# A change to a kernel

A Trainium2 kernel in Tile for eight cores. Each change is traced through the code before it is run; then its result is given, and at the end why.

## The inputs

From the reference program:

~~~python
kernel_name = 'mk_macaron_d2_jaxref_r8_be6ae6'
~~~

The reference program's inputs, by name, type and shape, before any split over the cores:

~~~text
L0_attn_x: bfloat16 [16, 512, 128]
L0_attn_WQ: bfloat16 [128, 128]
L0_attn_WK: bfloat16 [128, 128]
L0_attn_WV: bfloat16 [128, 128]
L0_ffn_Wg: bfloat16 [128, 8]
L0_ffn_bg: bfloat16 [8]
L0_ffn_W1: bfloat16 [8, 128, 512]
L0_ffn_b1: bfloat16 [8, 512]
L0_ffn_W2: bfloat16 [8, 512, 128]
L0_ffn_b2: bfloat16 [8, 128]
L1_attn_W_in: bfloat16 [512, 128]
L1_attn_conv_w1: bfloat16 [256, 4]
L1_attn_conv_b1: bfloat16 [256]
L1_attn_conv_w2: bfloat16 [256, 4]
L1_attn_conv_b2: bfloat16 [256]
L1_attn_conv_gates: bfloat16 [2]
L1_attn_W_x: bfloat16 [96, 256]
L1_attn_W_dt: bfloat16 [256, 64]
L1_attn_b_dt: bfloat16 [256]
L1_attn_A_log: bfloat16 [256, 16]
L1_attn_D_param: bfloat16 [256]
L1_attn_W_out: bfloat16 [128, 256]
L1_ffn_gate_w: bfloat16 [128, 8]
L1_ffn_w1: bfloat16 [8, 128, 512]
L1_ffn_b1: bfloat16 [8, 512]
L1_ffn_w2: bfloat16 [8, 512, 128]
L1_ffn_b2: bfloat16 [8, 128]
L1_ffn_gamma: bfloat16 [128]
L1_ffn_beta: bfloat16 [128]
~~~

## The kernel

This version passes the check below. Parts that the changes do not touch are left out, as marked.

~~~python
import concourse.bass as bass
import concourse.tile as tile
from concourse import mybir
from concourse.masks import make_identity
A = mybir.AluOpType
F = mybir.ActivationFunctionType
AX = mybir.AxisListType
BF = mybir.dt.bfloat16
FH = mybir.dt.float16
F32 = mybir.dt.float32
I32 = mybir.dt.int32
U32 = mybir.dt.uint32
CAP = 2458.0
EPS = 1e-5
NEG = -1.0e30
ALL = [list(range(8))]
def input_shard_spec():
    return {"L0_attn_x": (("core_a", "core_b", "hbm"), None, None)}
def kernel(tc, ins, outs):
    from contextlib import ExitStack
    nc = tc.nc
    V, S, G, PE, SP = nc.vector, nc.scalar, nc.gpsimd, nc.tensor, nc.sync
    out = outs[0]
    es = ExitStack()
    with es:
        cst = es.enter_context(tc.sbuf_pool(name="cst", bufs=1))
        wk = es.enter_context(tc.sbuf_pool(name="wk", bufs=2))
        w1p = es.enter_context(tc.sbuf_pool(name="w1p", bufs=1))
        htp = es.enter_context(tc.sbuf_pool(name="htp", bufs=6))
        f2p = es.enter_context(tc.sbuf_pool(name="f2p", bufs=4))
        hp = es.enter_context(tc.sbuf_pool(name="hp", bufs=3))
# ... lines 32 to 35 left out
        yp = es.enter_context(tc.psum_pool(name="yp", bufs=2))
        ap_ = es.enter_context(tc.psum_pool(name="ac", bufs=2))
        mp = es.enter_context(tc.psum_pool(name="mp", bufs=2))
        dram = es.enter_context(tc.tile_pool(name="dr", bufs=1, space=bass.MemoryType.DRAM))
        pid = V.partition_id()
        xin = ins["L0_attn_x"]
        xb = [w1p.tile([128, 4, 128], BF, name=f"xk0{h}") for h in range(2)]
        for h in range(2):
            SP.dma_start(out=xb[h][:], in_=xin[h, :, :].rearrange("(p j) d -> p j d", j=4))
        def load(name, shape, ap, dt=BF):
            t = cst.tile(shape, dt, name=name)
            SP.dma_start(out=t[:], in_=ap)
            return t
# ... lines 49 to 54 left out
        def load_moe(i, pre, w1, b1, w2, b2):
            W1[i] = cst.tile([128, 8, 512], BF, name=f"W1_{i}")
            W2[i] = cst.tile([128, 8, 4, 128], BF, name=f"W2_{i}")
            b1b[i] = load(f"b1b{i}", [128, 8, 4], ins[b1][:, :].rearrange("e (p c) -> p e c", c=4))
            b2r[i] = cst.tile([32, 4, 128], BF, name=f"b2r{i}")
            G.memset(b2r[i][:], 0.0)
            for q in range(4):
                SP.dma_start(out=W1[i][:, 2 * q : 2 * q + 2, :], in_=ins[w1][2 * q : 2 * q + 2, :, :].rearrange("e d f -> d e f"))
                SP.dma_start(out=W2[i][:, 2 * q : 2 * q + 2, :, :], in_=ins[w2][2 * q : 2 * q + 2, :, :].rearrange("e (p c) d -> p e c d", c=4))
            for j in range(4):
                SP.dma_start(out=b2r[i][8 * j : 8 * j + 8, j, :], in_=ins[b2][:, :])
        load_moe(0, "L0", "L0_ffn_W1", "L0_ffn_b1", "L0_ffn_W2", "L0_ffn_b2")
        WQ = load("WQ", [128, 128], ins["L0_attn_WQ"][:, :])
        WK = load("WK", [128, 128], ins["L0_attn_WK"][:, :])
        WV = load("WV", [128, 128], ins["L0_attn_WV"][:, :])
# ... lines 70 to 83 left out
        idf = cst.tile([128, 128], F32, name="idf")
        make_identity(nc, idf[:])
        idb = cst.tile([128, 128], BF, name="idb")
        idh = cst.tile([128, 128], FH, name="idh")
        G.tensor_copy(out=idb[:], in_=idf[:])
        G.tensor_copy(out=idh[:], in_=idf[:])
        onesb = cst.tile([128, 128], BF, name="onesb")
        G.memset(onesb[:], 1.0)
        U = cst.tile([128, 128], BF, name="U")
        G.affine_select(out=U[:], in_=onesb[:], pattern=[[1, 128]], compare_op=A.is_gt, fill=0.0, base=0, channel_multiplier=-1)
        cmask = cst.tile([128, 128], BF, name="cmask")
        G.memset(cmask[:], 0.0)
        G.affine_select(out=cmask[:], in_=cmask[:], pattern=[[-1, 128]], compare_op=A.is_ge, fill=NEG, base=0, channel_multiplier=1)
        iota8 = cst.tile([128, 8], F32, name="iota8")
        G.iota(iota8[:], pattern=[[1, 8]], base=0, channel_multiplier=0, allow_small_or_imprecise_dtypes=True)
        rtab = cst.tile([128, 16], F32, name="rtab")
        G.memset(rtab[:, 0:8], 1.0)
        G.memset(rtab[:, 8:16], 0.0)
        rlt = cst.tile([128, 8], F32, name="rlt")
        V.tensor_copy(out=rlt[:], in_=rtab[:, bass.ds(8 - pid, 8)])
        def tof(src, shape, name):
            t = cst.tile(shape, F32, name=name)
            G.tensor_copy(out=t[:], in_=src[:])
            return t
# ... lines 108 to 112 left out
        x = [cst.tile([128, 4, 128], F32, name=f"x{h}") for h in range(2)]
        for h in range(2):
            G.tensor_copy(out=x[h][:], in_=xb[h][:])
        def rsqrt(v, n):
            y = wk.tile([128, n], F32, name="rs_y")
            t = wk.tile([128, n], F32, name="rs_t")
            V.tensor_scalar(out=y[:].bitcast(I32), in0=v[:].bitcast(I32), scalar1=1, scalar2=None, op0=A.arith_shift_right)
            V.tensor_scalar(out=y[:].bitcast(I32), in0=y[:].bitcast(I32), scalar1=-1.0, scalar2=float(0x5F3759DF), op0=A.mult, op1=A.add)
            for _ in range(2):
                V.scalar_tensor_tensor(out=t[:], in0=y[:], scalar=-0.5, in1=y[:], op0=A.mult, op1=A.mult)
                V.tensor_tensor(out=t[:], in0=t[:], in1=v[:], op=A.mult)
                V.scalar_tensor_tensor(out=y[:], in0=t[:], scalar=1.5, in1=y[:], op0=A.add, op1=A.mult)
            return y
        epsq = cst.tile([128, 2], F32, name="epsq")
        G.memset(epsq[:, 0:1], EPS)
        G.memset(epsq[:, 1:2], EPS * EPS)
        def ln(h, dt, double=False, act=False, src=None, nact=False):
            src = x[h] if src is None else src
            st = wk.tile([128, 4, 6], F32, name="ln_st")
            mv = wk.tile([128, 4, 2], F32, name="ln_mv")
            for j in range(4):
                V.bn_stats(out=st[:, j, :], in_=src[:, j, :])
            for j in range(4):
                V.bn_aggr(out=mv[:, j, :], in_=st[:, j, :])
            yield
            n = 8 if double else 4
            if act:
                r = wk.tile([128, n], F32, name="ln_ra")
                lv = wk.tile([128, n], F32, name="ln_lv")
# ... lines 142 to 145 left out
            else:
                ve = wk.tile([128, n], F32, name=f"ln_ve{n}")
# ... lines 148 to 152 left out
            xn = f2p.tile([128, 4, 128], F32, name="f2k") if dt == F32 else wk.tile([128, 4, 128], dt, name="xnh")
            if nact:
                nb = wk.tile([128, 4], F32, name="ln_nb")
# ... lines 156 to 161 left out
            if double:
                ca = wk.tile([128, 4], F32, name="ln_ca")
                cbv = wk.tile([128, 4], F32, name="ln_cb")
# ... lines 165 to 171 left out
        def residual(h, res, eng):
            ca, cbv = res
            for j in range(4):
                eng.tensor_scalar(out=x[h][:, j, :], in0=x[h][:, j, :], scalar1=ca[:, j : j + 1], scalar2=cbv[:, j : j + 1], op0=A.mult, op1=A.add)
        def route(h, xf, i):
            ps = mp.tile([128, 4, 8], F32, name="mps")
            for j in range(4):
                PE.matmul(ps[:, j, :], lhsT=xf[:, j * 128 : (j + 1) * 128], rhs=Wg[i][:], start=True, stop=True)
            yield
            lg = wk.tile([128, 4, 8], F32, name="lg")
            if i == 0:
                V.tensor_tensor(out=lg[:], in0=ps[:], in1=bg0[:].unsqueeze(1).to_broadcast([128, 4, 8]), op=A.add)
            else:
                V.tensor_copy(out=lg[:], in_=ps[:])
            mx = wk.tile([128, 4, 8], F32, name="mx")
            mi = wk.tile([128, 4, 8], U32, name="mi")
            for j in range(4):
                V.max(out=mx[:, j, :], in_=lg[:, j, :])
                V.max_index(out=mi[:, j, :], in_max=mx[:, j, :], in_values=lg[:, j, :])
            yield
            idx = wk.tile([128, 4, 2], F32, name="idx")
            V.tensor_copy(out=idx[:], in_=mi[:, :, 0:2])
            oh = wk.tile([128, 4, 2, 8], BF, name=f"oh{h}")
            for k in range(2):
                V.tensor_tensor(out=oh[:, :, k, :], in0=iota8[:].unsqueeze(1).to_broadcast([128, 4, 8]), in1=idx[:, :, k : k + 1].to_broadcast([128, 4, 8]), op=A.is_equal)
            df = wk.tile([128, 4], F32, name=f"df{h}")
            V.tensor_tensor(out=df[:], in0=mx[:, :, 0], in1=mx[:, :, 1], op=A.subtract)
            yield
            return oh, df
        def halfgates(th):
            g = wk.tile([128, 4, 2], F32, name="g")
            V.tensor_scalar(out=g[:, :, 0], in0=th[:], scalar1=0.25, scalar2=0.25, op0=A.mult, op1=A.add)
            V.tensor_scalar(out=g[:, :, 1], in0=th[:], scalar1=-0.25, scalar2=0.25, op0=A.mult, op1=A.add)
            return g
        def gates(oh, g, h):
            w = wk.tile([128, 4, 8], F32, name=f"w{h}")
            t = wk.tile([128, 4, 8], F32, name="wt")
            V.tensor_tensor(out=w[:], in0=oh[:, :, 0, :], in1=g[:, :, 0:1].to_broadcast([128, 4, 8]), op=A.mult)
            V.tensor_tensor(out=t[:], in0=oh[:, :, 1, :], in1=g[:, :, 1:2].to_broadcast([128, 4, 8]), op=A.mult)
            V.tensor_tensor(out=w[:], in0=w[:], in1=t[:], op=A.add)
            return w
        def gatesT(w, h):
            ps = mp.tile([32, 128], F32, name="mps")
            PE.transpose(ps[:], w[:].rearrange("p j e -> p (j e)"), idf[:])
            wT = wk.tile([32, 128], FH, name=f"wT{h}")
            V.tensor_copy(out=wT[:], in_=ps[:])
            return wT
        def capacity(ohs):
            cps = mp.tile([128, 16], F32, name="mps")
            n = 0
            for h in range(2):
                for j in range(4):
                    PE.matmul(cps[:], lhsT=onesb[:], rhs=ohs[h][:, j, :, :], start=(n == 0), stop=(n == 7))
                    n += 1
            mine = wk.tile([128, 16], F32, name="cmine")
            V.tensor_copy(out=mine[:], in_=cps[:])
            every = wk.tile([128, 8, 16], F32, name="cevery")
            with tc.collective(replica_groups=ALL, shared_outs=[every[:]], sems=1) as cc:
                (recv,) = cc.sems
                inc = cc.remote_dma_broadcast_einops(every[:], mine[:], remote_sem=recv, repeat="R p f -> S p R f")
                cc.wait_inc(recv, 16, acquire=[every[:]])
            pos = []
            for h in range(2):
                pps = mp.tile([128, 4, 16], F32, name="mps")
                seq = []
                for jj in range(4):
                    seq.append((pps[:], U, ohs[h][:, jj, :, :].rearrange("p k e -> p (k e)").unsqueeze(1).to_broadcast([128, 4, 16])))
                if h == 1:
                    for jj in range(4):
                        seq.append((pps[:], onesb, ohs[0][:, jj, :, :].rearrange("p k e -> p (k e)").unsqueeze(1).to_broadcast([128, 4, 16])))
                for jj in range(3):
                    seq.append((pps[:, jj + 1 :, :], idb, ohs[h][:, jj, :, :].rearrange("p k e -> p (k e)").unsqueeze(1).to_broadcast([128, 3 - jj, 16])))
                for q, (o, l, r) in enumerate(seq):
                    PE.matmul(o, lhsT=l[:], rhs=r, start=(q == 0), stop=(q == len(seq) - 1), skip_group_check=True)
                ph = wk.tile([128, 4, 16], F32, name=f"pos{h}")
                V.tensor_copy(out=ph[:], in_=pps[:])
                pos.append(ph)
            em = wk.tile([128, 8, 16], F32, name="em")
            V.tensor_tensor(out=em[:], in0=every[:], in1=rlt[:].unsqueeze(2).to_broadcast([128, 8, 16]), op=A.mult)
            base = wk.tile([128, 16], F32, name="base")
            V.reduce_sum(out=base[:], in_=em[:].rearrange("p r k -> p k r"), axis=AX.X)
            tot = wk.tile([128, 8], F32, name="tot")
            V.reduce_sum(out=tot[:], in_=every[:, :, 0:8].rearrange("p r k -> p k r"), axis=AX.X)
            V.tensor_tensor(out=base[:, 8:16], in0=base[:, 8:16], in1=tot[:], op=A.add)
            thr = wk.tile([128, 16], F32, name="thr")
            V.tensor_scalar(out=thr[:], in0=base[:], scalar1=-1.0, scalar2=CAP, op0=A.mult, op1=A.add)
            res = []
            for h in range(2):
                kp = wk.tile([128, 4, 16], F32, name="kp")
                V.tensor_tensor(out=kp[:], in0=pos[h][:], in1=thr[:].unsqueeze(1).to_broadcast([128, 4, 16]), op=A.is_lt)
                o2 = wk.tile([128, 4, 2, 8], F32, name=f"ohk{h}")
                V.tensor_tensor(out=o2[:].rearrange("p j k e -> p j (k e)"), in0=kp[:], in1=ohs[h][:].rearrange("p j k e -> p j (k e)"), op=A.mult)
                res.append(o2)
            return res
        class Moe:
            def __init__(self, i, h, pool=True, wide=0, yact=False):
                self.yact = yact
                self.i, self.h, self.pool, self.wide = i, h, pool, wide
                self.out = None
                self.hT = {}
                self.acc = None
                self.pend, self.ypend = [], []
                self.w = None
                self.done1 = self.done2 = 0
                self.last8 = False
            def prep(self, act=False, lnact=False, src=None, nact=False):
                h, i = self.h, self.i
                self.xT = wk.tile([128, 512], FH, name=f"xT{h}")
                xn, res = yield from ln(h, F32, double=(i == 1), act=lnact, src=src, nact=nact)
                ps = mp.tile([128, 512], F32, name="mps")
                for j in range(4):
                    PE.transpose(ps[:, j * 128 : (j + 1) * 128], xn[:, j, :], idf[:])
                yield
                self.xf = xf = f2p.tile([128, 512], F32, name="f2k")
                if act:
                    if i == 1:
                        S.activation(self.xT[:], ps[:], F.Identity, scale=gaf[:, 0:1], bias=bef[:, 0:1])
                    else:
                        S.copy(self.xT[:], ps[:])
                if nact:
                    S.activation(xf[:], ps[:], F.Identity, scale=gaf[:, 0:1], bias=bef[:, 0:1])
                elif i == 1:
                    V.tensor_scalar(out=xf[:], in0=ps[:], scalar1=gaf[:, 0:1], scalar2=bef[:, 0:1], op0=A.mult, op1=A.add)
                else:
                    V.tensor_copy(out=xf[:], in_=ps[:])
                if not act:
                    V.tensor_copy(out=self.xT[:], in_=xf[:])
                if res is not None:
                    residual(h, res, V if not act else G)
                yield
            def route(self):
                self.oh, self.df = yield from route(self.h, self.xf, self.i)
            def th(self):
                self.t = wk.tile([128, 4], F32, name="th")
                S.activation(self.t[:], self.df[:], F.Tanh, scale=0.5)
            def gate(self, oh=None):
                self.w = gates(self.oh if oh is None else oh, halfgates(self.t), self.h)
            def mm1(self, e, c0, c1):
                i = self.i
                if c0 == 0:
                    if self.wide == 2:
                        t = w1p.tile([128, 4, 512], FH, name=f"{'BC'[e // 4]}b{e % 4}")
                        self.hT[e] = [t[:, 0:2, :], t[:, 2:4, :]]
                    elif self.wide == 1 and e >= 6:
                        self.hT[e] = [dap.tile([128, 2, 512], FH, name="dA")[:] for _ in range(2)]
                    else:
                        t = htp.tile([128, 4, 512], FH, name="hT")
                        self.hT[e] = [t[:, 0:2, :], t[:, 2:4, :]]
                hT = self.hT[e]
                for c in range(c0, c1):
                    ps = mm.tile([128, 512], F32, name="mm1")
                    PE.matmul(ps[:], lhsT=W1[i][:, e, c::4], rhs=self.xT[:], start=True, stop=True)
                    S.activation(hT[c // 2][:, c % 2, :], ps[:], F.Gelu if i == 1 else F.Gelu_apprx_tanh, bias=b1[i][:, e, c : c + 1])
            def mm2(self, e, j0, j1):
                i, h = self.i, self.h
                hT = self.hT[e]
                if j0 == 0:
                    if self.w is None and len(self.ypend) >= 2:
                        self.y = ap_.tile([128, 4, 128], F32, name="acc")
                    else:
                        self.y = yp.tile([128, 4, 128], F32, name="y")
                y = self.y
                for j in range(j0, j1):
                    for c in range(4):
                        PE.matmul(y[:, j, :], lhsT=hT[c // 2][:, c % 2, j * 128 : (j + 1) * 128], rhs=W2[i][:, e, c, :], start=(c == 0), stop=(c == 3))
                if j1 == 4:
                    del self.hT[e]
                    self.ypend.append((e, y))
            def gate_y(self):
                while self.ypend and self.w is not None:
                    e, y = self.ypend.pop(0)
                    if self.last8 and e == 3:
                        self.wT = gatesT(self.w, self.h)
                    if self.last8 and e == 4:
                        self.acc = ap_.tile([128, 4, 128], F32, name="acc")
                        PE.matmul(self.acc[:], lhsT=self.wT[:], rhs=b2r[self.i][:], start=True, stop=True)
                    if self.last8 and e >= 5:
                        if e == 5:
                            self.open_rest()
                        for j in range(4):
                            self.add_direct(e, y, j)
                        continue
                    yg = ygp.tile([128, 4, 128], FH, name="yg")
                    if self.yact:
                        for j in range(4):
                            S.activation(yg[:, j, :], y[:, j, :], F.Copy, scale=self.w[:, j, e : e + 1])
                    else:
                        V.tensor_tensor(out=yg[:], in0=y[:], in1=self.w[:, :, e : e + 1].to_broadcast([128, 4, 128]), op=A.mult)
                    self.pend.append((e, yg))
                    if e == (5 if self.pool else 2):
                        self.wT = gatesT(self.w, self.h)
                    if self.ypend:
                        self.flush()
            def flush(self):
                while self.pend:
                    e, yg = self.pend.pop(0)
                    first = 6 if self.pool else 0
                    if e < first:
                        self.last = G.tensor_tensor(out=x[self.h][:], in0=x[self.h][:], in1=yg[:], op=A.add)
                        continue
                    if e == first:
                        self.acc = ap_.tile([128, 4, 128], F32, name="acc")
                    PE.matmul(self.acc[:], lhsT=idh[:], rhs=yg[:], start=(e == first), stop=(e == 7), skip_group_check=True)
                    if e == 6:
                        PE.matmul(self.acc[:], lhsT=self.wT[:], rhs=b2r[self.i][:], start=False, stop=False, skip_group_check=True)
            def open_rest(self):
                self.flush()
                self.rest = f2p.tile([128, 4, 128], F32, name="f2k")
                V.tensor_tensor(out=self.rest[:], in0=x[self.h][:], in1=self.acc[:], op=A.add)
            def add_direct(self, e, y, j):
                o = self.rest[:, j, :] if e < 7 else self.out[j // 2][:, (j % 2) * 128 : (j % 2) * 128 + 128]
                V.scalar_tensor_tensor(out=o, in0=y[:, j, :], scalar=self.w[:, j, e : e + 1], in1=self.rest[:, j, :], op0=A.mult, op1=A.add)
            def finish(self):
                self.gate_y()
                self.flush()
                if self.out is None:
                    V.tensor_tensor(out=x[self.h][:], in0=x[self.h][:], in1=self.acc[:], op=A.add)
                else:
                    for u in range(2):
                        V.tensor_tensor(out=self.out[u][:].rearrange("p (j d) -> p j d", j=2), in0=x[self.h][:, 2 * u : 2 * u + 2, :], in1=self.acc[:, 2 * u : 2 * u + 2, :], op=A.add)
        fifo = []
        cur = [None]
        def half1(m):
            e, k = m.done1 // 2, m.done1 % 2
            m.mm1(e, 2 * k, 2 * k + 2)
            m.done1 += 1
            fifo.append((m, e, k))
        def pick(m, pri, early, only=False):
            cand = fifo if cur[0] is None else [t for t in fifo if t[0] is cur[0]]
            if cur[0] is None and pri is not None:
                cand = [t for t in fifo if t[0] is pri] + [t for t in fifo if t[0] is not pri and not only]
            seen = set()
            for t in cand:
                q, e, k = t
                if id(q) in seen:
                    continue
                seen.add(id(q))
                if (q.w is None and not early) or (q.w is None and k == 0 and len(q.ypend) >= (4 if q.pool else 3)) or q.done1 < 2 * e + 2 or (q is m and q.done1 == 2 * e + 2):
                    if pri is None:
                        return None
                    continue
                fifo.remove(t)
                cur[0] = q if k == 0 else None
                return t
            return None
        def tick(m=None, side=None, n=1, fast=False, lagj=0, pri=None, early=False, only=False):
            first, second = [], []
            if m is not None and m.done1 < 16:
                e, k = m.done1 // 2, m.done1 % 2
                first = [(e, 2 * k), (e, 2 * k + 1)]
                m.done1 += 1
            for _ in range(2 if (len(fifo) > (3 if fast else 4) or m is None) else 1):
                t = pick(m, pri, early, only)
                if t is None:
                    break
                second += [(t[0], t[1], 2 * t[2]), (t[0], t[1], 2 * t[2] + 1)]
            if first:
                fifo.append((m, first[0][0], first[0][1] // 2))
            per = (len(second) + 1) // 2 if first else len(second)
            for u in range(2):
                if first:
                    m.mm1(first[u][0], first[u][1], first[u][1] + 1)
                for q, e, j in second[u * per : (u + 1) * per]:
                    q.mm2(e, j, j + 1)
                    if j == lagj:
                        q.gate_y()
                    if j == max(lagj + 1, 3 if m is not None else 1):
                        q.flush()
                    if j == 3 and e == 7:
                        q.finish()
            if side is not None:
                for _ in range(n):
                    next(side, None)
        def settle(q):
            while cur[0] is q:
                _, e, k = pick(None, None, False)
                q.mm2(e, 2 * k, 2 * k + 2)
            q.gate_y()
            q.flush()
        def drain(m, side=None, n=1):
            while any(q is m for q, _, _ in fifo):
                tick(None, side, n)
        C, vaug, pT = {}, [], []
        def setup_attn():
            mps_ = mp.tile([128, 128], F32, name="mps")
            PE.matmul(mps_[:], lhsT=WQ[:], rhs=WK[:], start=True, stop=True)
            Mqk = C['Mqk'] = cst.tile([128, 128], FH, name="Mqk")
            V.tensor_copy(out=Mqk[:], in_=mps_[:])
            wtp = mp.tile([128, 128], BF, name="mps")
            PE.transpose(wtp[:], WV[:], idb[:])
            WVT = C['WVT'] = cst.tile([128, 128], BF, name="WVT")
            V.tensor_copy(out=WVT[:], in_=wtp[:])
            vaug[:] = [cst.tile([128, 4, 130], FH, name="vaug")] * 2
            pT[:] = [cst.tile([128, 4, 512], FH, name="pT")] * 2
            G.memset(vaug[0][:], 1.0)
            G.memset(pT[0][:], 0.0)
        def xT_nat(h, name, act=False):
            xn, _ = yield from ln(h, FH)
            ps = mp.tile([128, 512], FH, name="mps")
            for j in range(4):
                PE.transpose(ps[:, j * 128 : (j + 1) * 128], xn[:, j, :], idh[:])
            yield
            xT = wk.tile([128, 512], FH, name=name)
            o, i = xT[:].rearrange("d (p j) -> d j p", j=4), ps[:].rearrange("d (j p) -> d j p", j=4)
            if act:
                S.copy(o, i)
            else:
                V.tensor_copy(out=o, in_=i)
            return xT
        def attn_a(h, st):
            xT = yield from xT_nat(h, "xTn")
            qps = mp.tile([128, 512], F32, name="mps")
            PE.matmul(qps[:], lhsT=C["Mqk"][:], rhs=xT[:], start=True, stop=True)
            qT = hp.tile([128, 512], FH, name="hs")
            V.tensor_scalar(out=qT[:], in0=qps[:], scalar1=float(128.0**-0.5), scalar2=None, op0=A.mult)
            yield
            nm = wk.tile([128, 4], F32, name="snm")
            m4 = wk.tile([128, 4], F32, name="sm")
            st["ss"], st["nm"] = [], nm
            for i in range(4):
                n = (i + 1) * 128
                sp_ = mp.tile([128, 512], F32, name="mps")
                PE.matmul(sp_[:, 0:n], lhsT=qT[:, i * 128 : n], rhs=xT[:, 0:n], start=True, stop=False, skip_group_check=True)
                PE.matmul(sp_[:, i * 128 : n], lhsT=idb[:], rhs=cmask[:], start=False, stop=True, skip_group_check=True)
                z = hp.tile([128, 512], BF, name="db")
                V.tensor_scalar(out=z[:, 0:n], in0=sp_[:, 0:n], scalar1=0.0, scalar2=NEG, op0=A.is_equal, op1=A.mult)
                s = f2p.tile([128, 512], F32, name="f2k")
                V.tensor_tensor_reduce(out=s[:, 0:n], in0=sp_[:, 0:n], in1=z[:, 0:n], scale=1.0, scalar=-3.0e38, op0=A.add, op1=A.max, accum_out=m4[:, i : i + 1])
                G.tensor_scalar(out=nm[:, i : i + 1], in0=m4[:, i : i + 1], scalar1=-1.0, scalar2=None, op0=A.mult)
                st["ss"].append(s)
                yield
            vps = mp.tile([128, 4, 128], F32, name="mps")
# ... lines 504 to 507 left out
        def attn_b(h, st):
            ps = []
            for i in range(4):
                n = (i + 1) * 128
                p = dap.tile([128, 512], FH, name="dA")
                S.activation(p[:, 0:n], st["ss"][i][:, 0:n], F.Exp, bias=st["nm"][:, i : i + 1])
                ps.append(p)
            yield
            for i in range(4):
                n = (i + 1) * 128
                p = ps[i]
                tp = mp.tile([128, 4, 128], FH, name="mps")
                for tb in range(i + 1):
                    PE.transpose(tp[:, tb, :], p[:, tb * 128 : (tb + 1) * 128], idh[:])
                V.tensor_copy(out=pT[h][:, 0 : i + 1, i * 128 : n], in_=tp[:, 0 : i + 1, :])
                yield
            for jj in range(2):
                ops = mp.tile([128, 2, 130], F32, name="mps")
                for j2 in range(2):
                    j = jj * 2 + j2
                    for tb in range(4):
                        PE.matmul(ops[:, j2, 0:129], lhsT=pT[h][:, tb, j::4], rhs=vaug[h][:, tb, 0:129], start=(tb == 0), stop=(tb == 3))
                ri = wk.tile([128, 2], F32, name="ri")
                V.reciprocal(out=ri[:], in_=ops[:, :, 128])
                for j2 in range(2):
                    j = jj * 2 + j2
                    V.scalar_tensor_tensor(out=x[h][:, j, :], in0=ops[:, j2, 0:128], scalar=ri[:, j2 : j2 + 1], in1=x[h][:, j, :], op0=A.mult, op1=A.add)
                yield
        def setup_mamba():
# ... lines 537 to 541 left out
            dg = cst.tile([128, 2, 2, 4, 128], BF, name="dg")
# ... lines 543 to 546 left out
            dD = cst.tile([128, 2, 128], BF, name="dD")
# ... lines 548 to 550 left out
            WinT = cst.tile([128, 4, 128], BF, name="WinT")
            tp = mp.tile([128, 4, 128], BF, name="mps")
# ... lines 553 to 555 left out
            WxT = cst.tile([128, 2, 96], BF, name="WxT")
            tp = mp.tile([128, 2, 96], BF, name="mps")
# ... lines 558 to 560 left out
            WdtT = cst.tile([64, 2, 128], BF, name="WdtT")
            tp = mp.tile([64, 2, 128], BF, name="mps")
# ... lines 563 to 565 left out
            WoT = cst.tile([128, 2, 128], BF, name="WoT")
            tp = mp.tile([128, 2, 128], BF, name="mps")
# ... lines 568 to 571 left out
            An = cst.tile([128, 2, 16], F32, name="An")
# ... lines 573 to 575 left out
            gm = cst.tile([128, 2], F32, name="gm")
            gmx = cst.tile([128, 1], F32, name="gmx")
# ... lines 578 to 580 left out
            gs = cst.tile([128, 1], F32, name="gs")
# ... lines 582 to 585 left out
            Wxg = cst.tile([128, 2, 2, 96], FH, name="Wxg")
# ... lines 587 to 589 left out
            dgm = cst.tile([128, 2, 128], FH, name="dgm")
# ... lines 591 to 593 left out
            r["xpad"] = [[cst.tile([128, 518], FH, name=f"xpad{h}{c}") for c in range(2)] for h in range(2)]
# ... lines 595 to 598 left out
        bcd = [dram.tile([32, 512], FH, name=f"bcd{h}") for h in range(2)]
        def evac(act, o, i):
            if act:
                S.copy(o, i)
            else:
                V.tensor_copy(out=o, in_=i)
        def mamba_1(h, r, m, act=False):
            m["xT"] = yield from xT_nat(h, "xTn", act)
            yield
            for c in range(2):
                ps = mp.tile([128, 512], F32, name="mps")
                PE.matmul(ps[:], lhsT=r["WinT"][:, c, :], rhs=m["xT"][:], start=True, stop=True)
                evac(act or c == 0, r["xpad"][h][c][:, 6:518], ps[:])
            yield
        def mamba_2(h, r, m, act=False):
            m["xc"], m["zs"], m["xk"] = [], [], []
            for c in range(2):
                xk = []
                for k in range(2):
                    ps = mp.tile([128, 512], F32, name="mps")
# ... lines 619 to 621 left out
                    t = w1p.tile([128, 512], FH, name=f"xk{k}{c}")
# ... lines 623 to 628 left out
            def zproj(c):
                ps = mp.tile([128, 512], F32, name="mps")
                PE.matmul(ps[:], lhsT=r["WinT"][:, 2 + c, :], rhs=m["xT"][:], start=True, stop=True)
                z = wk.tile([128, 512], FH, name=f"zs{c}")
                S.activation(z[:], ps[:], F.Silu)
                m["zs"].append(z)
            zproj(0)
            ps = mp.tile([96, 512], F32, name="mps")
            for q in range(4):
                PE.matmul(ps[:], lhsT=r["Wxg"][:, q % 2, q // 2, :], rhs=m["xk"][q // 2][q % 2][:], start=(q == 0), stop=(q == 3))
            bc = w1p.tile([96, 512], FH, name="bc")
            dtl = f2p.tile([64, 512], FH, name="f2k")
            evac(act, dtl[:], ps[0:64, :])
            S.copy(bc[64:96, :], ps[64:96, :])
            SP.dma_start(out=bcd[h][:], in_=bc[64:96, :])
            m["dtl"] = dtl[:]
            zproj(1)
            m["Bb"] = [w1p.tile([128, 4, 512], FH, name=f"Bb{q}") for q in range(4)]
            m["Cb"] = [w1p.tile([128, 4, 512], FH, name=f"Cb{q}") for q in range(4)]
            for q in range(4):
                SP.dma_start(out=m["Bb"][q][:], in_=bcd[h][4 * q : 4 * q + 4, :].partition_broadcast(128))
                SP.dma_start(out=m["Cb"][q][:], in_=bcd[h][16 + 4 * q : 20 + 4 * q, :].partition_broadcast(128))
        def mamba_3(h, r, m, pe=False):
            for c in range(2):
                xk = m["xk"][c]
                xcc = wk.tile([128, 512], FH, name=f"xc{c}")
                if pe:
                    ps = mp.tile([128, 512], F32, name="mps")
# ... lines 657 to 665 left out
        def mamba_4(h, r, m):
            m["dls"], m["dxs"], m["yz"] = [], [], []
            for c in range(2):
                ps = mp.tile([128, 512], F32, name="mps")
                PE.matmul(ps[:], lhsT=r["WdtT"][:, c, :], rhs=m["dtl"], start=True, stop=True)
                dl = w1p.tile([128, 512], F32, name=f"dl{c}")
                S.activation(dl[:], ps[:], F.Softplus, bias=r["bdtf"][:, c : c + 1])
                m["dls"].append(dl)
        def mamba_5(m, quick=False):
            for c in range(2):
                dx = wk.tile([128, 512], BF, name=f"dx{c}")
                (V if quick and c == 0 else G).tensor_tensor(out=dx[:], in0=m["dls"][c][:], in1=m["xc"][c][:], op=A.mult)
                m["dxs"].append(dx)
        def scan_a(r, m, q):
            c, n = q // 8, (q % 8) * 2
            dA = dap.tile([128, 2, 512], BF, name="dA")
            for q2 in range(2):
                S.activation(dA[:, q2, :], m["dls"][c][:], F.Exp, scale=r["An"][:, c, n + q2 : n + q2 + 1])
            m.setdefault("dA", {})[q] = dA
        late, accq = [], []
        def scan_late():
            while late:
                late.pop(0)()
        def acc_flush(keep=0):
            while len(accq) > keep:
                accq.pop(0)()
        def scan_b(r, m, q, direct=False, keep=2):
            c, n = q // 8, (q % 8) * 2
            dA = m["dA"].pop(q)
            db = hp.tile([128, 2, 512], BF, name="db")
            if direct:
                for q2 in range(2):
                    ps = mm.tile([128, 512], F32, name="mm1")
                    for c2 in range(2):
                        PE.matmul(ps[:], lhsT=r["WxT"][:, c2, 64 + n + q2 : 65 + n + q2].to_broadcast([128, 128]), rhs=m["xc"][c2][:], start=(c2 == 0), stop=(c2 == 1))
                    V.tensor_tensor(out=db[:, q2, :], in0=ps[:], in1=m["dxs"][c][:], op=A.mult)
            else:
                G.tensor_tensor(out=db[:], in0=m["dxs"][c][:].unsqueeze(1).to_broadcast([128, 2, 512]), in1=m["Bb"][n // 4][:, n % 4 : n % 4 + 2, :], op=A.mult)
            hs = hp.tile([128, 2, 512], BF, name="hs")
            for q2 in range(2):
                V.tensor_tensor_scan(out=hs[:, q2, :], data0=dA[:, q2, :], data1=db[:, q2, :], initial=0.0, op0=A.mult, op1=A.add)
                if q2 == 0:
                    scan_late()
            def cmul():
                hc = hcp.tile([128, 2, 512], BF, name="hc")
                (G if q % 2 == 1 and not (m["last"] and q > 12) else V).tensor_tensor(out=hc[:], in0=hs[:], in1=m["Cb"][n // 4][:, n % 4 : n % 4 + 2, :], op=A.mult)
                def acc():
                    if n == 0:
                        m[f"yps{c}"] = ap_.tile([128, 512], F32, name="acc")
                        PE.matmul(m[f"yps{c}"][:], lhsT=r["dD"][:, c, :], rhs=m["xc"][c][:], start=True, stop=False)
                    for q2 in range(2):
                        PE.matmul(m[f"yps{c}"][:], lhsT=idb[:], rhs=hc[:, q2, :], start=False, stop=(n + q2 == 15))
                accq.append(acc)
            late.append(cmul)
            acc_flush(keep)
        def scan_end(m, c, keep=0):
            acc_flush(keep)
            t = w1p.tile([128, 512], BF, name=f"yz{c}")
            V.tensor_tensor(out=t[:], in0=m[f"yps{c}"][:], in1=m["zs"][c][:], op=A.mult)
            m["yz"].append(t)
        def mamba_b(h, r, m):
            ops = mp.tile([128, 4, 128], F32, name="mps")
            for j in range(4):
                for c in range(2):
                    PE.matmul(ops[:, j, :], lhsT=m["yz"][c][:, j::4], rhs=r["WoT"][:, c, :], start=(c == 0), stop=(c == 1))
            V.tensor_tensor(out=x[h][:], in0=ops[:], in1=x[h][:], op=A.add)
        def send(m, last):
            h = m.h
            ev = []
            for u in range(2):
                if last:
                    ev.append(w1p.tile([128, 8, 256], BF, name=f"Bb{u}"))
                else:
                    ev.append(htp.tile([128, 8, 256], BF, name="hT"))
# ... lines 740 to 744 left out
            for u in range(2):
                SP.dma_start(
                    out=out[:, :, :].rearrange("(r b) (p j) d -> b p r j d", b=2, j=4)[h, :, :, 2 * u : 2 * u + 2, :].rearrange("p r j d -> p r (j d)"),
                    in_=ev[u][:],
                )
        def run(*gens):
            gens = list(gens)
            while gens:
                for g in list(gens):
                    if next(g, gens) is gens:
                        gens.remove(g)
        def chain(*gens):
            for g in gens:
                yield from g
        def attention(h, st):
            yield from attn_a(h, st)
        warm = cst.tile([128, 1], F32, name="warm")
        V.memset(warm[:], 0.0)
        ACT, PEE, DVE = mybir.EngineType.Activation, mybir.EngineType.PE, mybir.EngineType.DVE
        A0, A1 = Moe(0, 0), Moe(0, 1)
        B0, B1 = Moe(0, 0, wide=2), Moe(0, 1, wide=1)
        C0, C1 = Moe(1, 0, pool=False, wide=2), Moe(1, 1, pool=False)
        D0, D1 = Moe(1, 0, pool=False), Moe(1, 1)
        D1.last8 = True
        for m in (D0, D1):
            m.out = [wk.tile([128, 256], BF, name=f"omine{u}") for u in range(2)]
        with tc.manual_schedule(engines={ACT}):
            with tc.manual_schedule(engines={PEE}):
                S.activation(warm[:], warm[:], F.Gelu_apprx_tanh)
                run(A0.prep(act=True, src=xb[0]), A1.prep(act=True, src=xb[1]))
                p = chain(A0.route(), A1.route())
                for _ in range(3):
                    tick(A0, p, 3)
                run(p)
                A0.th()
                A1.th()
                ohk = capacity([A0.oh, A1.oh])
                for _ in range(2):
                    tick(A0, early=True)
                for _ in range(2):
                    tick(A0, early=True, fast=True)
                A0.gate(ohk[0])
                A1.gate(ohk[1])
                A0.gate_y()
                A0.flush()
                while A0.done1 < 16:
                    tick(A0, fast=True)
                while any(q is A0 for q, _, _ in fifo):
                    tick(None)
                    tick(A1, fast=True)
            if True:
                setup_attn()
                st = {}
                p = attn_a(0, st)
                for _ in range(9):
                    tick(A1, p, 1)
                run(p)
                p = chain(attn_b(0, st), B0.prep(act=True))
                next(p)
                while A1.done1 < 16:
                    tick(A1, p, 2, fast=True)
                run(p)
                drain(A1)
                st1 = {}
                p = chain(attn_a(1, st1), B0.route())
                for _ in range(11):
                    tick(B0, p, 1)
                run(p)
                with tc.issue_after(A1.last.ins if hasattr(A1.last, 'ins') else A1.last):
                    r = setup_mamba()
                p = attn_b(1, st1)
                next(p)
                while B0.done1 < 16:
                    tick(B0, p, 2)
                run(p)
            with tc.manual_schedule(engines={PEE}):
                run(chain(B1.prep(act=True), B1.route()))
                half1(B1)
                B0.th()
                B1.th()
                ohk = capacity([B0.oh, B1.oh])
                for _ in range(2):
                    half1(B1)
                    tick(None, early=True, pri=B0)
                    tick(None, early=True, pri=B0)
                half1(B1)
                B0.gate(ohk[0])
                B1.gate(ohk[1])
                B0.gate_y()
                B0.flush()
                n = 0
                while any(q is B0 for q, _, _ in fifo):
                    tick(B1 if n % 2 == 0 else None, pri=B0)
                    n += 1
                p = chain(C0.prep(act=True), C0.route())
                next(p)
                for _ in range(4):
                    tick(B1, p, 1)
                for _ in range(2):
                    tick(C0, p, 1, fast=True, pri=C0)
                run(p)
                C0.th()
                C0.gate()
                settle(B1)
                while C0.done1 < 16:
                    tick(C0, fast=True, pri=C0, only=True)
                while any(q is C0 for q, _, _ in fifo):
                    tick(None, pri=C0)
                m0, m1 = {"last": False}, {"last": True}
                with tc.manual_schedule(engines={DVE}):
                    p = mamba_1(0, r, m0)
                    next(p), next(p), next(p)
                    print("B1", B1.done1, len(fifo))
                    for _ in range(4):
                        tick(B1, fast=True)
                    next(p)
                    tick(B1, fast=True)
                    run(p)
                    while B1.done1 < 16:
                        tick(B1, fast=True)
                    run(mamba_2(0, r, m0))
                    mamba_4(0, r, m0)
                    run(mamba_3(0, r, m0))
                    mamba_5(m0, True)
                    q = chain(C1.prep(act=True, nact=True), C1.route())
                    ne = [0]
                    def exps(upto):
                        while ne[0] <= min(upto, 31):
                            scan_a(r, (m0, m1)[ne[0] // 16], ne[0] % 16)
                            ne[0] += 1
                    def step(g, **kw):
                        scan_b(r, (m0, m1)[g // 16], g % 16, **kw)
                        if g in (9, 17, 25):
                            acc_flush(1)
                        if g in (10, 18, 26):
                            scan_end((m0, m0, m1)[g // 8 - 1], (g // 8 - 1) % 2, 3)
# ... lines 881 to 883 left out
                    exps(7)
                    drain(B1)
                    next(q), next(q), next(q)
                    step(1)
                    next(q), next(q)
                    step(2)
                    run(q)
                    tick(C1)
                    tick(C1)
# ... lines 893 to 898 left out
                    for g in range(5, 8):
                        for _ in range(4):
                            if C1.done1 < 16:
                                tick(C1, lagj=2)
                        step(g, keep=3)
                    exps(13)
                    g = 8
                    while any(q is C1 for q, _, _ in fifo):
                        tick(None, lagj=2)
                        if any(q is C1 for q, _, _ in fifo):
                            step(g)
                            g += 1
                    exps(15)
                    print("g", g)
                    p = mamba_1(1, r, m1, True)
                    next(p), next(p), next(p)
                    S.activation(warm[:], warm[:], F.Silu)
                    step(g)
                    g += 1
                    run(p)
                    q = mamba_2(1, r, m1, True)
                    for _ in range(2):
                        next(q), next(q)
                        step(g, keep=3)
                        g += 1
                    run(q)
                    step(g, keep=3)
                    g += 1
                    mamba_4(1, r, m1)
                    acc_flush(2)
                    run(mamba_3(1, r, m1, True))
                    while g < 15:
                        step(g)
                        g += 1
                    mamba_5(m1, True)
                    while g < 16:
                        exps(g + 7)
                        step(g)
# ... lines 937 to 943 left out
                    mamba_b(0, r, m0)
                    p = chain(D0.prep(act=True, nact=True), D0.route())
                    next(p), next(p), next(p)
                    step(19)
                    next(p), next(p)
                    exps(27)
                    step(20)
                    run(p)
                    tick(D0)
                    D0.th()
# ... lines 954 to 956 left out
                    for g in range(22, 27):
                        for _ in range(3):
                            if D0.done1 < 16:
                                tick(D0, lagj=2)
                        step(g)
                    while D0.done1 < 16:
                        tick(D0, lagj=2)
                    exps(31)
                    g = 27
                    while any(q is D0 for q, _, _ in fifo):
                        if g < 31:
                            step(g)
                            g += 1
                        tick(None, lagj=2)
                    while g < 32:
                        step(g)
                        g += 1
                    send(D0, False)
                    S.activation(warm[:], warm[:], F.Gelu)
                    scan_late()
                    scan_end(m1, 1)
                    mamba_b(1, r, m1)
                    p = chain(D1.prep(act=True), D1.route())
                    for _ in range(5):
                        next(p)
                    tick(D1)
                    for _ in range(4):
                        tick(D1, p, 1)
                    run(p)
                    D1.th()
                    D1.gate()
                    while D1.done1 < 16:
                        tick(D1, fast=True)
                    while len([1 for q, e, _ in fifo if e < 7]):
                        t = pick(None, None, False)
                        D1.mm2(t[1], 2 * t[2], 2 * t[2] + 2)
                        D1.gate_y()
                    y = ap_.tile([128, 4, 128], F32, name="acc")
                    for j in range(4):
                        for c in range(4):
                            PE.matmul(y[:, j, :], lhsT=D1.hT[7][c // 2][:, c % 2, j * 128 : (j + 1) * 128], rhs=W2[1][:, 7, c, :], start=(c == 0), stop=(c == 3))
                    for j in range(4):
                        D1.add_direct(7, y, j)
                    send(D1, True)
~~~

## The check

Each version is built for the chip and then run in the instruction-level simulator with its race detector on. The run must end, and the outputs must be finite and agree with the reference within bounds. A version can fail by a data race, a semaphore race, a deadlock, NaN or inf, wrong values, a read of memory that it has not written, or a refusal by the build. The simulator fills memory that was never written with NaN and refuses most reads of bytes that still belong to an earlier tile. Tile gives a tile its slot at its first write; tiles of one tag take their slots in the order in which the code first writes them, while other ready work may be reordered; a deadlock over slots is found when the kernel is built. The race detector takes semaphore waits and drains, with what follows from them, as order. Queue order serves between TensorE's matmuls and transposes, except in the row-tile case below; on another engine it does not order a compute instruction's write after an earlier compute instruction's read, whatever the distance. It also counts as data races, when nothing orders them, two engines on one PSUM bank and 32-partition quadrant, reads included; two matmuls from different row tiles of one tiling mode into one bank and quadrant; and two Pool instructions in which different Q7 cores both read or both write the same 16 partitions, the cores being counted from each operand's start partition. A wait on an engine's compute instruction covers its earlier compute instructions. Most reads of SBUF or PSUM bytes last written under another tensor's name are refused, padding included.

## Change 1, to the kernel above

~~~diff
--- before.py
+++ after.py
@@ -274,6 +274,7 @@
                 self.w = None
                 self.done1 = self.done2 = 0
                 self.last8 = False
+                self.stash, self.nst, self.st, self.ngate = False, 0, None, 0
             def prep(self, act=False, lnact=False, src=None, nact=False):
                 h, i = self.h, self.i
                 self.xT = wk.tile([128, 512], FH, name=f"xT{h}")
@@ -326,7 +327,7 @@
                 i, h = self.i, self.h
                 hT = self.hT[e]
                 if j0 == 0:
-                    if self.w is None and len(self.ypend) >= 2:
+                    if self.w is None and len(self.ypend) - self.nst >= 2:
                         self.y = ap_.tile([128, 4, 128], F32, name="acc")
                     else:
                         self.y = yp.tile([128, 4, 128], F32, name="y")
@@ -336,9 +337,16 @@
                         PE.matmul(y[:, j, :], lhsT=hT[c // 2][:, c % 2, j * 128 : (j + 1) * 128], rhs=W2[i][:, e, c, :], start=(c == 0), stop=(c == 3))
                 if j1 == 4:
                     del self.hT[e]
+                    if self.stash and self.w is None and e < 5:
+                        if e % 4 == 0:
+                            self.st = htp.tile([128, 4, 4, 128], FH, name="hT")
+                        V.tensor_copy(out=self.st[:, e % 4, :, :], in_=y[:])
+                        y = self.st[:, e % 4, :, :]
+                        self.nst += 1
                     self.ypend.append((e, y))
-            def gate_y(self):
-                while self.ypend and self.w is not None:
+            def gate_y(self, n=99):
+                while self.ypend and self.w is not None and n > 0:
+                    n -= 1
                     e, y = self.ypend.pop(0)
                     if self.last8 and e == 3:
                         self.wT = gatesT(self.w, self.h)
@@ -357,10 +365,12 @@
                             S.activation(yg[:, j, :], y[:, j, :], F.Copy, scale=self.w[:, j, e : e + 1])
                     else:
                         V.tensor_tensor(out=yg[:], in0=y[:], in1=self.w[:, :, e : e + 1].to_broadcast([128, 4, 128]), op=A.mult)
+                    if self.stash:
+                        e, self.ngate = self.ngate, self.ngate + 1
                     self.pend.append((e, yg))
                     if e == (5 if self.pool else 2):
                         self.wT = gatesT(self.w, self.h)
-                    if self.ypend:
+                    if self.ypend and n > 0:
                         self.flush()
             def flush(self):
                 while self.pend:
@@ -406,7 +416,7 @@
                 if id(q) in seen:
                     continue
                 seen.add(id(q))
-                if (q.w is None and not early) or (q.w is None and k == 0 and len(q.ypend) >= (4 if q.pool else 3)) or q.done1 < 2 * e + 2 or (q is m and q.done1 == 2 * e + 2):
+                if (q.w is None and not early) or (q.w is None and k == 0 and len(q.ypend) >= (99 if q.stash else 4 if q.pool else 3)) or q.done1 < 2 * e + 2 or (q is m and q.done1 == 2 * e + 2):
                     if pri is None:
                         return None
                     continue
@@ -437,7 +447,7 @@
                         q.gate_y()
                     if j == max(lagj + 1, 3 if m is not None else 1):
                         q.flush()
-                    if j == 3 and e == 7:
+                    if j == 3 and e == 7 and q.w is not None:
                         q.finish()
             if side is not None:
                 for _ in range(n):
@@ -708,7 +718,7 @@
                     scan_late()
             def cmul():
                 hc = hcp.tile([128, 2, 512], BF, name="hc")
-                (G if q % 2 == 1 and not (m["last"] and q > 12) else V).tensor_tensor(out=hc[:], in0=hs[:], in1=m["Cb"][n // 4][:, n % 4 : n % 4 + 2, :], op=A.mult)
+                (G if q % 2 == 1 and not (m["last"] and q > 13) else V).tensor_tensor(out=hc[:], in0=hs[:], in1=m["Cb"][n // 4][:, n % 4 : n % 4 + 2, :], op=A.mult)
                 def acc():
                     if n == 0:
                         m[f"yps{c}"] = ap_.tile([128, 512], F32, name="acc")
@@ -762,7 +772,8 @@
         V.memset(warm[:], 0.0)
         ACT, PEE, DVE = mybir.EngineType.Activation, mybir.EngineType.PE, mybir.EngineType.DVE
         A0, A1 = Moe(0, 0), Moe(0, 1)
-        B0, B1 = Moe(0, 0, wide=2), Moe(0, 1, wide=1)
+        B0, B1 = Moe(0, 0, pool=False, wide=2), Moe(0, 1, wide=1)
+        B0.stash = True
         C0, C1 = Moe(1, 0, pool=False, wide=2), Moe(1, 1, pool=False)
         D0, D1 = Moe(1, 0, pool=False), Moe(1, 1)
         D1.last8 = True
@@ -815,27 +826,33 @@
                 p = attn_b(1, st1)
                 next(p)
                 while B0.done1 < 16:
-                    tick(B0, p, 2)
+                    tick(B0, p, 2, early=True)
                 run(p)
             with tc.manual_schedule(engines={PEE}):
-                run(chain(B1.prep(act=True), B1.route()))
+                p = chain(B1.prep(act=True), B1.route())
+                next(p), next(p), next(p)
+                print("B0", len(fifo))
+                for _ in range(3):
+                    tick(None, early=True, pri=B0)
+                run(p)
                 half1(B1)
                 B0.th()
                 B1.th()
                 ohk = capacity([B0.oh, B1.oh])
-                for _ in range(2):
+                while any(q is B0 for q, _, _ in fifo):
+                    tick(None, early=True, pri=B0)
                     half1(B1)
-                    tick(None, early=True, pri=B0)
-                    tick(None, early=True, pri=B0)
-                half1(B1)
+                while B1.done1 < 6:
+                    half1(B1)
                 B0.gate(ohk[0])
                 B1.gate(ohk[1])
-                B0.gate_y()
-                B0.flush()
-                n = 0
-                while any(q is B0 for q, _, _ in fifo):
-                    tick(B1 if n % 2 == 0 else None, pri=B0)
-                    n += 1
+                B0.ypend.sort(key=lambda t: t[0] < 5)
+                for k in range(8):
+                    B0.gate_y(1)
+                    if k % 2 and B1.done1 < 12:
+                        tick(B1)
+                    B0.flush()
+                B0.finish()
                 p = chain(C0.prep(act=True), C0.route())
                 next(p)
                 for _ in range(4):
~~~

### Trace

1. Hunks in order.
- `__init__`: adds the fields `stash`, `nst`, `st`, `ngate`.
- `mm2`: the test for borrowing an `acc` bank becomes `len(self.ypend) - self.nst >= 2`. For a stashing Moe with e < 5, y is copied to an `htp` tile (tag `hT`, fp16 [128,4,4,128]).
- `gate_y`: takes a count n and renumbers e through `ngate`.
- `pick`: limit 99 for a stashing Moe.
- `tick`: `finish` only with a gate.
- `cmul`: q = 13 of the last half moves from V to G.
- B0 becomes `pool=False` and stashes.
- The schedule: early mm2 of B0, three ticks inside B1's prep, a new gating loop.

2. Does the stash fit its tag? An `hT` tile is 4·512·2 = 4096 bytes a partition; `st` is 4·4·128·2 = 4096 bytes. The slot does not grow. B0 itself is `wide=2` and keeps its hidden tiles in `w1p`, so only `st` takes `htp` slots: one at e = 0, one at e = 4.

3. The early ticks by hand. After `drain(A1)` the fifo is empty. Eleven plain ticks give B0.done1 = 11 and 11 entries, since `pick` returns None without `early`. First early tick: done1 = 12, fifo length 11 > 4, two picks (0,0) and (0,1). `q.done1 == 2 * e + 2` is 12 == 2, false. So one expert per tick; five ticks do e = 0..4 and leave (5,0)..(7,1), 6 entries. At each j0 == 0, len(ypend) equals nst, so y is in `yp`, 2 slots, each freed by the V copy, which waits on PE only. No cycle.

4. Who writes the stash before it is read? e = 0..3 fill planes 0..3 of the first tile; e = 4 fills plane 0 of the second. `y = self.st[:, e % 4, :, :]` is bound while `self.st` is the right tile, so the later rebinding does not disturb the earlier entries. Planes 1..3 of the second tile are never read. `y[:]` on this slice is [128,4,128], as `gate_y` needs; the operand is SBUF fp16 at partition 0, legal for V.

5. The three ticks inside B1's prep: m is None, so two picks each: e5, e6, e7. len − nst is 0, 1, 2, so y5 and y6 take the two `yp` slots and y7 an `acc` bank. Would `finish` run at e7 without a gate? `if j == 3 and e == 7 and q.w is not None` closes that. These ticks allocate no `mps`. The following `while any(q is B0 ...)` is empty, and `while B1.done1 < 6` brings B1 to e0..e2.

6. Gating. The stable sort gives 5,6,7,0,1,2,3,4. Is the right gate used after the renumbering? The product reads `self.w[:, :, e : e + 1]` before `e, self.ngate = self.ngate, self.ngate + 1`, so the true expert index selects the weight. The renumbered e runs 0..7: `acc` opens with start at 0, wT is made at 2, b2 enters at 6 with start False, stop comes at 7. The sum has all eight terms and the bias once. `finish` adds acc to x[0] on V. The stash rounds y to fp16, a format yg already had.

7. Accumulator banks at this point: y7 holds one of `ap_`'s 2 slots, B0.acc takes the other at k = 0. B1 asks for no `acc` in this loop, because it only reaches e2 and has its gate. y7 is read at k = 2. No third claimant.

8. Could the B1 ticks block on `yp` or `htp`? They come at k = 1, 3, 5, 7. At k = 1, y5 and y6 have already been gated in code order, so B1's y0 gets a slot. `htp` then holds st0, st1, e0, e1, e2, e3: six of 6. The seventh, e4, comes at k = 5, when e0's tile has had its mm2 (k = 1). Even were st0's slot wanted, its last reader is the V product at k = 6, which does not wait for e4's activation: the PE matmuls ahead of it need only earlier tiles. The size of `ygp` is not shown; each yg's reader (a PE flush or a G add) depends on no later yg, so no cycle appears.

9. Fifo picks there: lengths 6, 5, 4, 4 give 2, 2, 1, 1 picks: B1 e0, e1, e2. done1 = 10, fifo (3,0)..(4,1), cur None.

10. B1 is now further on than before; does the later schedule cope? Four ticks: done1 = 14, e3 and e4 done. First C0 tick: length 4 > 3, two picks, e5. Second: length 3, one pick (6,0), cur = B1; its `gate_y` gates e5 and makes wT. That `mps` bank beside C0's prep or route is at most the second of `mp`'s 2. `settle(B1)` takes (6,1), for which done1 = 14 suffices, gates e6, adds e5 on G and opens B1.acc with b2.

11. Does the open B1.acc starve C0? `ap_` has 2 slots: B1.acc and C0.acc. C0 has its gate, so its y tiles stay in `yp`. C0's loop has two entries in the fifo, one pick per tick; at done1 = 16 only e7 is left, which the `pri=C0` loop takes. C0.acc is freed by its `finish`. The groups are in different banks, so neither start flag clears the other's bits: the Trainium skill's page "PSUM — Partial Sum Buffer" limits the clearing to the output's own bank and quadrants.

12. Mamba region. The two first B1 ticks issue e7. The next three pick nothing, since `q is m and q.done1 == 2 * e + 2` is 16 == 16; they return without a loop. By the end of `drain(B1)` a tick with m None has picked both halves of e7, and `finish` has run with w set. C1.prep is first advanced after that line, so x[1] is complete. Three lines before `exps(7)` are left out and are not guessed at. e7 can still hold two `dA` tiles when `exps(7)` writes; their reader is e7's mm2, which needs only earlier ACT work, so ACT cannot block it. B1.acc is released by that `finish`, before both `yps` tiles are needed: `acc_flush(keep)` leaves the first two.

13. cmul on G at q = 13: hs and Cb are SBUF, out is SBUF, all from partition 0, the same Q7 core split. The Trainium skill's GPSIMD page denies Pool PSUM access; none is touched. PE reads hc through a tracked dependency.

14. Removed waits: the old gate_y/flush pair and the B0 loop went with their work; no explicit wait is lost. `A1.last` is still set, as A1 remains pooled; B0 sets no `last` and no printed line asks for it.

15. Weighing: no fault found. The riskiest access is the stash under an `hT` slot, read after B1 has begun to claim slots; it is closed by the slot count in step 8 and by binding the slice at append. What remains open includes the unseen `ygp`, `dap` and `mm` sizes. The forecast is that the version passes.

Verdict before the run: it passes the check (chance of passing: 84 in 100).

### Result

The version passed the check.

## Why change 1 passed

A near version deadlocked:

~~~text
concourse.bass_interp.DeadlockException: Deadlock detected!
Tile y_1864 (needed by I-1865, InstMatmult from kernel.py::337) is waiting for a slot of tag 'y' (without tag= or offset=, a tile's tag is its name) of pool 'yp' (bufs=2); all of that tag's slots are held by y_1655, y_1672.
If the tiles on a line above must be live at the same time, raise bufs= for their tag or give some of them another tag.
Core 0, ins I-1866, InstMatmult from kernel.py::337 deadlocked waiting for instruction I-1865, InstMatmult from kernel.py::337 to start in instruction I-1866
[cut]
~~~

From that version to this one:

~~~diff
--- before.py
+++ after.py
@@ -275,5 +275,5 @@
                 self.done1 = self.done2 = 0
                 self.last8 = False
-                self.stash, self.nst, self.st = False, 0, None
+                self.stash, self.nst, self.st, self.ngate = False, 0, None, 0
             def prep(self, act=False, lnact=False, src=None, nact=False):
                 h, i = self.h, self.i
@@ -366,4 +366,6 @@
                     else:
                         V.tensor_tensor(out=yg[:], in0=y[:], in1=self.w[:, :, e : e + 1].to_broadcast([128, 4, 128]), op=A.mult)
+                    if self.stash:
+                        e, self.ngate = self.ngate, self.ngate + 1
                     self.pend.append((e, yg))
                     if e == (5 if self.pool else 2):
@@ -845,5 +847,5 @@
                 B0.gate(ohk[0])
                 B1.gate(ohk[1])
-                print("B1", B1.done1)
+                B0.ypend.sort(key=lambda t: t[0] < 5)
                 for k in range(8):
                     B0.gate_y(1)
~~~

The tightest place is the pair of `yp` slots. When the gating loop starts, B0's experts 0 to 4 sit in SBUF. y5 and y6 fill both slots, and y7 sits in an `acc` bank because `len(self.ypend) - self.nst >= 2` is then true. The loop interleaves `tick(B1)` from k = 1, and B1's expert 0 needs a `y` slot.

The line that keeps this right is `B0.ypend.sort(key=lambda t: t[0] < 5)`. It makes the order 5, 6, 7, 0 to 4, so both slots have their V reader by k = 1, before B1's first matmul into `y`. The `ngate` counter lets the sorted order still open `acc` at 0, make `wT` at 2 and stop at 7, while the weight is indexed by the true expert.

Without the sort, y5 is gated at k = 5 and y6 at k = 6, after B1's request. The message shows exactly that shortage: `y_1864` waits while `y_1655` and `y_1672`, by the code's order y5 and y6, the last two `y` tiles before it, hold both slots. The manually ordered PE queue stops there. The product that would free y5 cannot run first: tiles of tag `yg` are first written in code order, and B1's own `yg` for its expert 0, which reads the blocked y, is written in the tick at k = 3, before y5's product at k = 5. This closes the cycle whatever the size of `ygp`. The slot limit comes from the code and the message.

The trace in hindsight. Step 8 decided it: y5 and y6 are gated before B1's first `y`, following the sort described in step 6. It treated that closure in one sentence, and step 15 ranked the `hT` stash as the riskiest access, whereas the near run broke on `yp`. The recount agrees: five early ticks, six entries left, picks of 2, 2, 1, 1, and B1.done1 = 10.

Step 15 left open the unprinted sizes of `ygp`, `dap` and `mm`, and step 12 the left-out lines before `exps(7)`. The pass settles those slot doubts for this build and schedule; it settles nothing about a chip.

To carry over. When work that needs a pool's slots is interleaved into a loop on a manually ordered engine, check that the loop's consumption order issues the readers of the tiles holding those slots before the first new request. If consumption is reordered, check too that any start, bias and stop keyed on the index follow the new order.
